# A change to a kernel

A Trainium2 kernel in raw Bass. Each change is traced through the code before it is run; then its result is given, and at the end why.

## The inputs

The reference program's inputs, by name, type and shape:

~~~text
L0_attn_x: float32 [2, 1024, 128]
L0_attn_Wq: float32 [128, 128]
L0_attn_bq: float32 [128]
L0_attn_Wk: float32 [128, 1024]
L0_attn_bk: float32 [1024]
L0_attn_Wv: float32 [128, 1024]
L0_attn_bv: float32 [1024]
L0_attn_Wo: float32 [1024, 128]
L0_attn_bo: float32 [128]
L0_attn_Wc: float32 [8, 64]
L0_ffn_group_centroids: float32 [8, 128]
L0_ffn_expert_centroids: float32 [32, 128]
L0_ffn_bias: float32 [32]
L0_ffn_wg: float32 [32, 128, 256]
L0_ffn_wu: float32 [32, 128, 256]
L0_ffn_wd: float32 [32, 256, 128]
L0_ffn_sg: float32 [128, 256]
L0_ffn_su: float32 [128, 256]
L0_ffn_sd: float32 [256, 128]
~~~

## The kernel

This version passes the check below. Parts that the changes do not touch are left out, as marked.

~~~python
from contextlib import ExitStack
import concourse.bass as bass
from concourse import mybir
F32 = mybir.dt.float32
F32R = mybir.dt.float32r
BF16 = mybir.dt.bfloat16
U32 = mybir.dt.uint32
I32 = mybir.dt.int32
ALU = mybir.AluOpType
ACT = mybir.ActivationFunctionType
AX = mybir.AxisListType
P = 128
B, T, D = 2, 1024, 128
NT = B * T // P
HT = T // P
E, G, K = 32, 8, 4
EG = E // G
KG = G // 2
HID = 256
HC = HID // P
CAP = int(B * T / E * K * 1.25)
PAIR = 2 * CAP
PT = PAIR // P
NPAIR = E // 2
SLOTS = E * CAP
SKIP = 2 * SLOTS
DX = D + 8
X_TOK, X_EXP = D, D + 1
RES = K * B * T
LAYER = 2 * RES
NH, LAT, HD = 16, 64, 8
HG = 4
NG = NH // HG
RW = 32
R0 = RW - 3 * HD
VP = 3 * LAT
SCALE = 1.0 / 8.0
NEG = -1.0e30
LN_FIRST = ((0, HT // 2), (HT // 2, HT))
LN_PART = {(0, 0): 0, (0, 1): 1, (1, None): 2, (2, 0): 3, (2, 1): 4, (3, None): 5, (4, None): 6, (5, 0): 7, (5, 1): 8}
LN_LAST = ((0, HT - 2), (HT - 2, HT))
C_ID, C_TRI, C_CS, C_ONE, C_I8, C_I32 = 0, 128, 256, 384, 512, 520
C_SQ, C_LQ, C_SK, C_LK, C_S2, C_L2, C_EPS = 552, 553, 554, 555, 556, 557, 558
C_TOK, C_EID, C_K, C_N = 560, 576, 581, 585
ROUTES = [(0, 0, HT // 2), (0, HT // 2, HT), (1, 0, HT), (0, 0, HT), (1, 0, HT - 2), (1, HT - 2, HT)]
L1 = 3
CUM_TURN = {0: 0, 1: 1, 2: 2, 4: 3, 5: 4}
LN_TURN = {0: 0, 1: 1, 2: 2, 4: 3, 5: 4}
TC = 256
NCH = T // TC
VISITS = [(0, g, tuple(range(NCH))) for g in range(NG)] + [(1, g, tuple(range(NCH - 1))) for g in range(NG - 1)] +\
    [(1, NG - 1, tuple(range(NCH)))] + [(1, g, (NCH - 1,)) for g in range(NG - 2, -1, -1)]
STEPS = [(v, c, j, p) for v, (b, g, chunks) in enumerate(VISITS) for c in chunks for j in range(2 * c + 1, -1, -1) for p in range(2)]
UNITS = [(v, c) for v, (b, g, chunks) in enumerate(VISITS) for c in chunks]
FIRST = [min(n for n, s in enumerate(STEPS) if s[0] == v) for v in range(len(VISITS))]
HALF = min(n for n, s in enumerate(STEPS) if VISITS[s[0]][0] == 1)
UNIT_FIRST = [min(n for n, s in enumerate(STEPS) if s[:2] == unit) for unit in UNITS]
UNIT_STEP = [max(n for n, s in enumerate(STEPS) if s[:2] == unit) for unit in UNITS]
UNIT_OF = [UNITS.index(s[:2]) for s in STEPS]
DIAG = [n for n, (v, c, j, p) in enumerate(STEPS) if j >= 2 * c]
U_LAST = len(UNITS) - 1
LOADED = [v for v in range(len(VISITS)) if v < 2 or VISITS[v][:2] != VISITS[v - 2][:2]]
LAG = 3
V_LN1, V_X, V_J, V_ROUTE, V_C = 1, 2, 3, NG, NG + 1
COMB_STEPS = (20, 24, 28, 32)
V_LAST = len(VISITS) - 1
TAIL = len(STEPS) + 1000
O_STEPS = [FIRST[V_LAST - 2] + 2 * i for i in range(HT - 2)]
S_STAT, S_ROWS, S_TURN, S_SCORE = FIRST[V_LAST - 1] - 2, FIRST[V_LAST - 1], FIRST[V_LAST - 1] + 1, FIRST[V_LAST] - 1
S_GROUP, S_EXP, S_HOT, S_GATE, S_COUNT = [FIRST[V_LAST] + k for k in (1, 3, 4, 4, 6)]
SCAT_STEPS = list(range(FIRST[V_C] + 10, FIRST[V_C] + 10 + K * HT))
SCAT_LAST = list(range(S_COUNT + 3, len(STEPS) + 5))
def steps_of(b):
    return range(HALF) if b == 0 else range(HALF, len(STEPS))
def step_width(n):
    v, c, j, p = STEPS[n]
    return P if j == 2 * c + 1 else TC
# ... lines 78 to 98 left out
EXTRA = [(O_STEPS[i], ("O", i)) for i in range(HT - 2)] + [(S_TURN, ("Y", 0, 3)), (S_TURN + 1, ("Y", 3, 6)), (S_SCORE, ("S", 4)),
         (S_COUNT, ("C", 4)), (TAIL, ("O", 6)), (TAIL, ("O", 7)), (TAIL, ("Y", 6, 8)), (TAIL, ("S", 5)), (TAIL, ("C", 5))]
PLAIN = [(v, item) for v in range(len(VISITS)) for item in row_items(v)]
N_EARLY = PLAIN.index((0, ("T", 1))) + 1
def row_steps():
    steps, end = [-1] * N_EARLY, 0
    for v, visit in enumerate(VISITS):
        mine = [k for k, (vk, item) in enumerate(PLAIN) if vk == v and k >= N_EARLY]
        last = max(UNIT_FIRST[U] for U, (vu, c) in enumerate(UNITS) if vu == v) - 2
        begin = 0 if v == 0 else max(end, FIRST[v - 1] + 4)
        steps += [begin + i * (last - begin) // len(mine) for i in range(len(mine))]
        end = last
    for U, unit in enumerate(UNITS):
        assert U < 2 or steps[PLAIN.index((unit[0], ("T", U)))] < UNIT_FIRST[U]
    assert steps == sorted(steps)
    return steps
ROWS = sorted([(step, 0, k, *PLAIN[k]) for k, step in enumerate(row_steps())] +
              [(step, 1, k, V_LAST, item) for k, (step, item) in enumerate(EXTRA)])
ROW_STEP = [row[0] for row in ROWS]
ROW_ITEMS = [row[3:] for row in ROWS]
ROW_NUMBER = {item if item[0] != "R" else (v, item): k for k, (v, item) in enumerate(ROW_ITEMS)}
LAST_ROWS = [k for k, step in enumerate(ROW_STEP) if step == TAIL]
def rows_at(step):
    return [k for k, s in enumerate(ROW_STEP) if s == step]
EVAC, RECIP, SCALE_AT, DRAIN = LAG + 1, LAG + 5, LAG + 10, 16
def units_at(step, delay, b):
    return [U for U, s in enumerate(UNIT_STEP) if s + delay == step and VISITS[UNITS[U][0]][0] == b]
LAST = [(0, 1), (1, 3), (3, 6), (6, 8)]
LAST_PE = 6
def loads(v):
    return sum(u <= v and u % 2 == v % 2 for u in LOADED)
def pv_bank(U, a):
    return 4 + 2 * (U % 2) + a
def score_bank(f):
    return {1: 4, 3: 2, 5: 4}.get(f, 6)
def program(nc, x, Wq, bq, WkT, bk, Wv, bv, Wo, bo, WcT, gcen, ecen, ebias, wg, wu, wd, sg, su, sd, consts, out):
    xbuf = nc.dram_tensor("xbuf", [SLOTS, DX], F32).ap()
    ybuf = nc.dram_tensor("ybuf", [RES, D], F32).ap()
    qkbuf = nc.dram_tensor("qkbuf", [B, 2, NH, RW, T], F32).ap()
    x_t = x.rearrange("b (n p) d -> p (b n) d", p=P)
    out_t = out.rearrange("b (n p) d -> p (b n) d", p=P)
    with ExitStack() as ctx:
        def sb(name, shape, dt=F32):
            return ctx.enter_context(nc.sbuf_tensor(name, shape, dt))
        def sem(name):
            return ctx.enter_context(nc.semaphore(name))
        PS = ctx.enter_context(nc.psum_tensor("PS", [P, 8, 512], F32))
        def flat(b0, n):
            return PS[:, b0:b0 + n, :].rearrange("p b n -> p (b n)")
# ... lines 148 to 172 left out
        gd = sb("gd", [P, 2, HT, K])
        ge = sb("ge", [P, 2, HT, K])
        gsum = sb("gsum", [P, HT])
        pos = sb("pos", [P, HT * K])
        over = sb("over", [P, HT * K])
        keep = sb("keep", [P, HT * K])
        slf = sb("slf", [P, HT * K])
        gate = sb("gate", [P, 2, HT * K])
        sidx = sb("sidx", [P, 2, HT * K], I32)
        eid = sb("eid", [P, PT])
        hit = sb("hit", [P, PT, K])
        kth = sb("kth", [P, PT])
        yidx = sb("yidx", [P, 2, PT], I32)
        sgw = sb("sgw", [P, HID])
        suw = sb("suw", [P, HID])
        sdw = sb("sdw", [P, HC, D])
        yg = sb("yg", [P, HT, K, D])
        wv_in = sb("wv_in", [P, NH * LAT])
        wo_in = sb("wo_in", [P, 8, D])
        bk2 = sb("bk2", [P, 8, 2])
        bvc = sb("bvc", [P, 8])
        brow = sb("brow", [1, D])
        Qx = [sb(f"Qx{i}", [P, T], F32R) for i in range(2)]
        Kz = [sb(f"Kz{i}", [P, HG, T], F32R) for i in range(2)]
        mxp = sb("mxp", [P, HT, NCH, HG])
        mxm = sb("mxm", [P, HT, HG])
        M = sb("M", [P, HT, HG, RW])
        pT = sb("pT", [P, 4, 512])
        wq = sb("wq", [P, NH * HD])
        wk = sb("wk", [P, NH * HD])
        qkb = sb("qkb", [P, 2])
        stage = [[sb(f"stage{i}{a}", [P, 512], F32R) for a in range(2)] for i in range(2)]
        den = [sb(f"den{i}", [P, TC]) for i in range(2)]
        rden = [sb(f"rden{i}", [P, 2, TC]) for i in range(2)]
        wcw = pT[:, 0, 0:2 * P - 2 * HD]
        wcT = wcw[:, P - 2 * HD:P].rearrange("p (a d) -> p a d", a=2)
        wq_in = pT[:, 2, 0:P]
        bq2 = pT[0:2, 2, P:2 * P]
        bor = pT[0:1, 2, 2 * P:3 * P]
        cen, cenn = [pT[0:G + E, 3, k * P:(k + 1) * P] for k in range(2)]
        area_o = sb("area_o", [P, HT * NH * LAT])
        area_v = sb("area_v", [P, HT * NH // 2 * VP])
        def parts(area, first, *shapes):
            views, at = [], first
            for shape, pattern, sizes in shapes:
                v = area[:, at:at + shape]
                views.append(v.rearrange(pattern, **sizes) if pattern else v)
                at += shape
            assert at <= area.shape[1]
            return views
        yT = area_o[:].rearrange("p (c t) -> p c t", c=NH // 2)
        vs = area_v[:].rearrange("p (j c k l) -> p j c k l", j=HT, c=NH // 2, k=3)
        def value_and_ones(j, h):
            at = (j * NH // 2 + h // 2) * VP + h % 2 * LAT
            return area_v[:, at:at + P]
        half = ("p (c n) -> p c n", dict(c=HC))
        sil0, sil1, hb0, hb1 = parts(area_v, 8 * HC * 512, *[(HC * 512, *half)] * 4)
        sil, hb = [sil0, sil1], [hb0, hb1]
        hp, = parts(area_o, 2 * HC * 512, (HC * 2 * 3 * P, "p (c a n) -> p c a n", dict(c=HC, a=2)))
        xeT0, xeT1 = parts(area_o, 4 * HC * 512, *[(PAIR, None, None)] * 2)
        xeT = [xeT0, xeT1]
        rows = (PAIR, "p (t d) -> p t d", dict(d=D))
        xrows = (PT * DX, "p (t d) -> p t d", dict(d=DX))
        yo0, yo1 = parts(area_o, 4 * HC * 512 + 2 * PAIR, rows, rows)
        yo = [yo0, yo1]
        yh, = parts(area_o, 0, (HT * K * D, "p (t k d) -> p t k d", dict(t=HT, k=K)))
        wkT, = parts(area_o, 0, (NH * LAT, None, None))
        wide = (2 * HID, "p (a n) -> p a n", dict(a=2))
        deep = (2 * HC * D, "p (a c n) -> p a c n", dict(a=2, c=HC))
        wgt0, wgt1, wut0, wut1, wdt0, wdt1, xe0, xe1 = parts(
            area_v, 0, wide, wide, wide, wide, deep, deep, xrows, xrows)
        wgt, wut, wdt, xe = [wgt0, wgt1], [wut0, wut1], [wdt0, wdt1], [xe0, xe1]
        by_e, by_g = ("p (n e) -> p n e", dict(e=E)), ("p (n e) -> p n e", dict(e=G))
        oh, pc, geq, es, mk, gs = parts(yg[:].rearrange("p t k d -> p (t k d)"), 0, *[(HT * K * E, *by_e)] * 2,
                                        (HT * KG * G, *by_g), *[(HT * E, *by_e)] * 2, (HT * G, *by_g))
        s_const = sem("s_const")
        s_x = [sem(f"s_x{h}") for h in range(4)]
        s_cen = sem("s_cen")
        s_w = sem("s_w")
        s_zero = sem("s_zero")
        s_zero1 = sem("s_zero1")
        s_fill = sem("s_fill")
        s_filly = sem("s_filly")
        s_cst = sem("s_cst")
        s_dve = sem("s_dve")
        s_csq = sem("s_csq")
        s_cn = sem("s_cn")
        s_cnn = sem("s_cnn")
        s_ct = sem("s_ct")
        s_ctc = sem("s_ctc")
        s_wk = sem("s_wk")
        s_ax = sem("s_ax")
        ln_stat = sem("ln_stat")
        ln_std = sem("ln_std")
        xn_ready = sem("xn_ready")
        xnT_ps = sem("xnT_ps")
        xnT_ready = sem("xnT_ready")
        sc_ready = sem("sc_ready")
        sc_read = sem("sc_read")
        sel_ready = sem("sel_ready")
        gd_ready = sem("gd_ready")
        ge_ready = sem("ge_ready")
        cum_ready = sem("cum_ready")
        slot_ready = sem("slot_ready")
        scat = sem("scat")
        sh_gu = sem("sh_gu")
        sh_sil = sem("sh_sil")
        sh_h = sem("sh_h")
        sh_y = sem("sh_y")
        sh_x = sem("sh_x")
        w_in = [sem(f"w_in{j}") for j in range(2)]
        d_in = [sem(f"d_in{j}") for j in range(2)]
        x_in = [sem(f"x_in{j}") for j in range(2)]
        xeT_ps = sem("xeT_ps")
        xeT_sb = sem("xeT_sb")
        gu_ready = sem("gu_ready")
        sil_ready = sem("sil_ready")
        h_ready = sem("h_ready")
        y_ps = sem("y_ps")
        y_sb = sem("y_sb")
        idx_step = sem("idx_step")
        y_begun = sem("y_begun")
        y_out = [sem(f"y_out{j}") for j in range(2)]
        gath = [sem(f"gath{t}") for t in range(HT)]
        gath_h = [sem(f"gath_h{q}") for q in range(len(LAST))]
        term = sem("term")
        total = sem("total")
        last_x = sem("last_x")
        comb = sem("comb")
        v_ps = sem("v_ps")
        v_a = sem("v_a")
        v_ones = sem("v_ones")
        row_ps = sem("row_ps")
        row_done = sem("row_done")
        high_ready = sem("high_ready")
        qk_out = [sem(f"qk_out{j}") for j in range(2)]
        qk_in = [sem(f"qk_in{j}") for j in range(2)]
        qk_const = sem("qk_const")
        qk_half = sem("qk_half")
        m_ready = sem("m_ready")
        st_ready = sem("st_ready")
        exp_done = sem("exp_done")
        pv_done = sem("pv_done")
        den_ready = sem("den_ready")
        y_free = sem("y_free")
        rec_ready = sem("rec_ready")
        rep_done = [sem(f"rep_done{j}") for j in range(2)]
        norm_done = sem("norm_done")
        rep_ps = sem("rep_ps")
        last_norm = sem("last_norm")
        wo_ps = sem("wo_ps")
        wo_x = sem("wo_x")
        s_out = sem("s_out")
        ident = cst[:, C_ID:C_ID + P]
        block = ctx.enter_context(nc.Block())
        N_W = 13 * 16
        @block.sync
        def _(sp):
            def x_in_part(h):
                sp.dma_start(xs[:, 4 * h:4 * h + 4, :], x_t[:, 4 * h:4 * h + 4, :]).then_inc(s_x[h], 16)
            x_in_part(0)
            sp.dma_start(cst[:], consts).then_inc(s_const, 16)
            sp.dma_start(cen[0:G, :], gcen).then_inc(s_cen, 16)
            sp.dma_start(cen[G:G + E, :], ecen).then_inc(s_cen, 16)
            sp.dma_start(ebb[:], ebias.partition_broadcast(P)).then_inc(s_cen, 16)
            for h in range(1, 4):
                x_in_part(h)
            sp.wait_ge(s_zero, 2)
            zt = Kz[0][:].rearrange("p h t -> p (h t)").bitcast(F32)
            zrow = SLOTS * DX // P // 4
            xb_flat = xbuf.rearrange("(p c) d -> p (c d)", p=P)
            for k in range(4):
                sp.dma_start(xb_flat[:, k * zrow:(k + 1) * zrow], zt[:, 0:zrow]).then_inc(s_fill, 16)
            sp.dma_start(sgw[:], sg).then_inc(s_w, 16)
            sp.dma_start(suw[:], su).then_inc(s_w, 16)
            sp.dma_start(sdw[:], sd.rearrange("(c p) d -> p c d", p=P)).then_inc(s_w, 16)
            sp.dma_start(wkT, WkT).then_inc(s_w, 16)
            sp.dma_start(wq_in, Wq).then_inc(s_w, 16)
            sp.dma_start(wv_in[:], Wv).then_inc(s_w, 16)
            sp.dma_start(wo_in[:], Wo.rearrange("(c p) d -> p c d", p=P)).then_inc(s_w, 16)
            for a in range(2):
                sp.dma_start(wcT[a * LAT:(a + 1) * LAT, a, :], WcT).then_inc(s_w, 16)
            sp.dma_start(bq2, bq).then_inc(s_w, 16)
            sp.dma_start(bk2[:], bk).then_inc(s_w, 16)
            sp.dma_start(bvc[:], bv).then_inc(s_w, 16)
            sp.dma_start(bor, bo.rearrange("(a n) -> a n", a=1)).then_inc(s_w, 16)
            yb_flat = ybuf.rearrange("(p c) d -> p (c d)", p=P)
            for k in range(2):
                sp.dma_start(yb_flat[:, k * HG * T:(k + 1) * HG * T], zt).then_inc(s_filly, 16)
            for b in range(B):
                sp.dma_start(qkbuf[b, 0, :, 0:R0, :], Kz[0][:, 1, :].bitcast(F32)).then_inc(qk_const, 16)
                sp.dma_start(qkbuf[b, 1, :, 2:R0, :], Kz[0][0:(R0 - 2) * NH, 1, :].bitcast(F32)).then_inc(qk_const, 16)
                sp.dma_start(qkbuf[b, 1, :, 0:2, :],
                             rden[0][0:4 * NH].rearrange("p a t -> p (a t)")).then_inc(qk_const, 16)
            def pair_in(L, n, j):
                first = isinstance(n, int)
                if first:
                    gate_up_in(n, j)
                    down_in(n, j)
                else:
                    sp.wait_ge(h_ready, n * 4 + (4 * NPAIR * L - 2))
                sp.wait_ge(scat, 64 * 16 * (L + 1))
                sp.dma_start(xe[j], xbuf[bass.ds(n * PAIR, PAIR)].rearrange("(c p) d -> p c d", p=P)).then_inc(x_in[j], 16)
                if not first:
                    gate_up_in(n, j)
                    sp.wait_ge(y_sb, n * 2 + 2 * NPAIR * L)
                    down_in(n, j)
            def gate_up_in(n, j):
                sp.dma_start(wgt[j], wg[bass.ds(n * 2, 2)].rearrange("e p h -> p e h")).then_inc(w_in[j], 16)
                sp.dma_start(wut[j], wu[bass.ds(n * 2, 2)].rearrange("e p h -> p e h")).then_inc(w_in[j], 16)
            def down_in(n, j):
                for a in range(2):
                    sp.dma_start(wdt[j][:, a], wd[bass.ds(n * 2 + a, 1)].rearrange("e (c p) d -> p (e c) d", p=P))\
                        .then_inc(d_in[j], 16)
            def expert_pairs(L):
                for j in range(2):
                    pair_in(L, j, j)
                with sp.Fori(0, NPAIR // 2 - 1) as it:
                    for j in range(2):
                        pair_in(L, it * 2 + (j + 2), j)
            def results(L, H, t):
                if t == 0:
                    for j in range(2):
                        sp.wait_ge(y_out[j], 16 * PT * NPAIR // 2 * (L + 1))
                if 2 * L + H > 0:
                    sp.wait_ge(comb, (2 * L + H - 1) * HT + t + 1)
                tile = H * HT + t
                sp.dma_start(yg[:, t], ybuf[tile * P * K:(tile + 1) * P * K].rearrange("(p k) d -> p k d", k=K))\
                    .then_inc(gath[t], 16)
            expert_pairs(0)
            for t in range(HT):
                results(0, 0, t)
            for t in range(HT):
                results(0, 1, t)
            def projected(k):
                _, b, q, half = ROW_ITEMS[k][1]
                n = 4 * b + 2 * half + q
                cols = slice(512 * half, 512 * half + 512)
                high, low = stage[n % 2]
                sp.wait_ge(row_done, k + 1)
                for r, part in enumerate((high, high, low) if q == 0 else (high, low, high)):
                    sp.dma_start(qkbuf[b, q, :, R0 + HD * r:R0 + HD * r + HD, cols], part[:].bitcast(F32))\
                        .then_inc(qk_out[n % 2], 16)
            def visit_in(v, cols, arrived):
                b, g, chunks = VISITS[v]
                heads = qkbuf[b, :, HG * g:HG * g + HG, :, cols]
                sp.dma_start(Qx[v % 2][:, cols].bitcast(F32), heads[0].rearrange("h r t -> (h r) t")).then_inc(arrived, 16)
                for hh in range(HG):
                    sp.dma_start(Kz[v % 2][RW * hh:RW * hh + RW, hh, cols].bitcast(F32), heads[1, hh]).then_inc(arrived, 16)
            def spread_sums(U):
                sp.wait_ge(rec_ready, U + 1)
                if U >= 2:
                    sp.wait_ge(norm_done, U - 1)
                for hh in range(HG):
                    for a in range(2):
                        first = LAT * (hh % 2) + RW * a
                        sp.dma_start(rden[U % 2][first:first + RW, hh // 2, :], den[U % 2][RW * hh:RW * hh + RW, :])\
                            .then_inc(rep_done[U % 2], 16)
            for h in range(2):
                for k in range(2 * h, 2 * h + 2):
                    projected(k)
                if h == 0:
                    sp.wait_ge(qk_const, 16 * 6)
                    sp.wait_ge(s_zero1, 1)
                    sp.wait_ge(s_fill, 64)
                    sp.wait_ge(s_filly, 32)
                for j in range(2):
                    sp.wait_ge(qk_out[j], 16 * 3 * (h + 1))
                visit_in(0, slice(512 * h, 512 * h + 512), (qk_half, qk_in[0])[h])
            visit_in(1, slice(0, T), qk_in[1])
            for step in range(len(STEPS) + DRAIN):
                for b in range(B):
                    for U in units_at(step, RECIP + 2, b):
                        if U < U_LAST:
                            spread_sums(U)
                for k in rows_at(step):
                    if ROW_ITEMS[k][1][0] == "J":
                        projected(k)
                if step in FIRST[1:-1] and FIRST.index(step) + 1 in LOADED:
                    v = FIRST.index(step) + 1
                    if v == NG:
                        for j in range(2):
                            sp.wait_ge(qk_out[j], 16 * 6 * 2)
                    sp.wait_ge(st_ready, step)
                    visit_in(v, slice(0, T), qk_in[v % 2])
            sp.wait_ge(pv_done, len(STEPS))
            expert_pairs(1)
            for q, (t0, t1) in enumerate(LAST):
                for t in range(2 * q, 2 * q + 2):
                    results(1, 0, t)
                sp.dma_start(yh[:, t0:t1], ybuf[(HT + t0) * P * K:(HT + t1) * P * K]
                             .rearrange("(t p k) d -> p t k d", k=K, p=P)).then_inc(gath_h[q], 16)
            for t in (0, 1, 2, 3, 8, 9, 10, 11, 4, 5, 6, 7, 12, 13, 14, 15):
                if HT <= t < HT + LAST_PE:
                    sp.wait_ge(last_x, t - HT + 1)
                else:
                    sp.wait_ge(comb, NT + 1 + (t if t < HT else t - LAST_PE))
                sp.dma_start(out_t[:, t, :], xs[:, t, :]).then_inc(s_out, 16)
            sp.wait_ge(s_out, 16 * NT)
        @block.gpsimd
        def _(pool):
            def zero_k(k, done):
                nc.gpsimd.memset(Kz[k][:].rearrange("p h t -> p (h t)").bitcast(F32), 0.0).then_inc(done, 1)
            zero_k(0, s_zero)
            def scatter(L, H, lo, hi):
                pool.wait_ge(s_fill, 16 * 4)
                for t in range(lo, hi):
                    for k in range(K):
                        scatter_one(L, H, t, k)
            def scatter_one(L, H, t, k):
                for f, route in enumerate(ROUTES):
                    if k == 0 and (L, H, t) == (f >= L1, *route[:2]):
                        pool.wait_ge(slot_ready, f + 1)
                pool.indirect_dma_start(
                    xbuf[:, :], bass.IndirectOffsetOnAxis(ap=sidx[:, H, t * K + k:t * K + k + 1], axis=0),
                    xn[:, H * HT + t, :], None, bounds_check=SLOTS - 1, oob_is_err=False).then_inc(scat, 16)
            def heads(b):
                for N in steps_of(b):
                    for U in units_at(N, SCALE_AT, b):
                        if U < U_LAST:
                            scale(U)
                    scatter_some(N)
                for step in range(steps_of(b)[-1] + 1, steps_of(b)[-1] + 1 + DRAIN):
                    for U in units_at(step, SCALE_AT, b):
                        if U < U_LAST:
                            scale(U)
                    scatter_some(step)
            def scatter_some(step):
                for H, steps in enumerate((SCAT_STEPS, SCAT_LAST)):
                    if step in steps:
                        tk = steps.index(step)
                        scatter_one(1, H, tk // K, tk % K)
            def scale(U):
                g, c = VISITS[UNITS[U][0]][1], UNITS[U][1]
                pool.wait_ge(y_free, 2 * (U + 1))
                pool.wait_ge(rep_done[U % 2], 16 * 2 * HG * (U // 2 + 1))
                y = yT[:, 2 * g:2 * g + 2, c * TC:(c + 1) * TC]
                nc.gpsimd.tensor_tensor(y, y, rden[U % 2][:], ALU.mult).then_inc(norm_done, 1)
            def results(L):
                pool.wait_ge(s_filly, 32)
                if L:
                    pool.wait_ge(comb, NT)
                with pool.Fori(0, NPAIR // 2) as it:
                    for j in range(2):
                        for a, tiles in enumerate(((0, 1), (2, 3, 4))):
                            pool.wait_ge(y_sb, it * 4 + (2 * NPAIR * L + 2 * j + a + 3))
                            pool.sem_inc(y_begun, 1)
                            for t in tiles:
                                pool.indirect_dma_start(
                                    ybuf[:, :], bass.IndirectOffsetOnAxis(ap=yidx[:, j, t:t + 1], axis=0),
                                    yo[j][:, t, :], None, bounds_check=RES - 1, oob_is_err=False).then_inc(y_out[j], 16)
            scatter(0, 0, 0, HT)
            scatter(0, 1, 0, HT)
            zero_k(1, s_zero1)
            results(0)
            nc.gpsimd.memset(vs[:, :, :, 1, :], 1.0).then_inc(v_ones, 1)
            for b in range(B):
                heads(b)
            for tk in range(len(SCAT_LAST), K * HT):
                scatter_one(1, 1, tk // K, tk % K)
            results(1)
        @block.scalar
        def _(act):
            act.wait_ge(s_const, 16)
            n_tables = [0]
            def load_table(function):
                nc.scalar.activation(table[:, n_tables[0]:n_tables[0] + 1], cst[0:1, C_ONE:C_ONE + 1], function)
                n_tables[0] += 1
            def ln_std_dev(r, part=None):
                a, b = LN_FIRST[part] if r in (0, 2) else LN_LAST[part] if r == 5 else (0, HT)
                if not part or r == 5:
                    load_table(ACT.Sqrt)
                act.wait_ge(ln_stat, LN_PART[r, part] + 1)
                nc.scalar.activation(std[:, a:b], mv[:, a:b, 1], ACT.Sqrt, bias=cst[:, C_EPS:C_EPS + 1])
                nc.scalar.activation(dev[:, a:b], mv[:, a:b, 1], ACT.Sqrt, scale=float(D)).then_inc(ln_std, 1)
            def centroid_norm():
                act.wait_ge(s_csq, 1)
                nc.scalar.activation(csq[:, 1:2], csq[:, 0:1], ACT.Sqrt).then_inc(s_cn, 1)
            def ln_scaled(r, H, halves=(0, 1)):
                for q in halves:
                    act.wait_ge(xnT_ps, 2 * LN_TURN[r] + q + 1)
                    nc.scalar.activation(xnT[:, H * T + 512 * q:H * T + 512 * q + 512], PS[:, q, :], ACT.Copy)\
                        .then_inc(xnT_ready, 1)
            def gates(f):
                H, a, b = ROUTES[f]
                load_table(ACT.Exp)
                act.wait_ge(gd_ready, f + 1)
                nc.scalar.activation(ge[:, H, a:b], gd[:, H, a:b], ACT.Exp).then_inc(ge_ready, 1)
            def shared(L):
                load_table(ACT.Silu)
                for q in range(4):
                    silu_rows(L, q)
            def silu_rows(L, q):
                for c in range(HC):
                    n = 8 * L + 2 * q + c
                    act.wait_ge(sh_gu, n + 1)
                    if n >= 4:
                        act.wait_ge(sh_h, n - 3)
                    nc.scalar.activation(sil[q % 2][:, c, :], PS[:, 2 + c, :], ACT.Silu).then_inc(sh_sil, 1)
            def last_part():
                silu_rows(1, 0)
                ln_std_dev(5, 1)
                silu_rows(1, 1)
                gates(5)
                load_table(ACT.Silu)
                for q in (2, 3):
                    silu_rows(1, q)
            def experts(L):
                turned(L, 0, 0)
                two_pairs(L, 0)
                with act.Fori(0, NPAIR // 2 - 2) as it:
                    two_pairs(L, it + 1)
                two_pairs(L, NPAIR // 2 - 1)
            def turned(L, it, j):
                act.wait_ge(xeT_ps, it * 2 + (NPAIR * L + j + 1))
                nc.scalar.activation(xeT[j][:], flat(0, 2)[:, 0:PAIR], ACT.Copy).then_inc(xeT_sb, 1)
            def two_pairs(L, it):
                for j in range(2):
                    for a in range(2):
                        for c in range(HC):
                            act.wait_ge(gu_ready, it * 8 + (4 * NPAIR * L + 4 * j + 2 * a + c + 1))
                            act.wait_ge(h_ready, it * 8 + (4 * NPAIR * L + 4 * j + 2 * a + c + 1))
                            nc.scalar.activation(sil[a][:, c, 0:CAP], PS[:, 2 + c, 0:CAP], ACT.Silu).then_inc(sil_ready, 1)
                        if a == 0 and not (isinstance(it, int) and it and j):
                            turned(L, it + j, 1 - j)
            def high_part(k):
                _, b, q, half = ROW_ITEMS[k][1]
                n = 4 * b + 2 * half + q
                act.wait_ge(row_ps, k + 1)
                if n >= 2:
                    act.wait_ge(qk_out[n % 2], 16 * 3 * (n // 2))
                nc.scalar.activation(stage[n % 2][0][:], PS[:, k % 2, :], ACT.Identity, bias=qkb[:, q:q + 1]).then_inc(high_ready, 1)
            def sums(U, p):
                act.wait_ge(pv_done, UNIT_STEP[U] + 1)
                if U >= 2:
                    act.wait_ge(rep_done[U % 2], 16 * 2 * HG * (U // 2))
                for a in range(2):
                    hh = 2 * p + a
                    ins = nc.scalar.activation(den[U % 2][RW * hh:RW * hh + RW, :],
                                               PS[LAT * (1 - a):LAT * (1 - a) + RW, pv_bank(U, a), TC * p:TC * p + TC], ACT.Copy)
                ins.then_inc(den_ready, 1)
            def latents(U, a):
                g, c = VISITS[UNITS[U][0]][1], UNITS[U][1]
                act.wait_ge(pv_done, UNIT_STEP[U] + 1)
                lanes = slice(LAT * a, LAT * a + LAT)
                nc.scalar.activation(yT[lanes, 2 * g:2 * g + 2, c * TC:(c + 1) * TC],
                                     PS[lanes, pv_bank(U, a), :].rearrange("p (c t) -> p c t", c=2), ACT.Copy).then_inc(y_free, 1)
            def unit_out(step, b):
                for part in range(4):
                    for U in units_at(step, EVAC + part, b):
                        if part < 2:
                            sums(U, part)
                        else:
                            latents(U, part - 2)
            def values(b, tiles):
                if b:
                    act.wait_ge(wo_ps, HT)
                for j in tiles:
                    if b and j == 2:
                        ln_std_dev(4)
                    if b and j == 4:
                        ln_scaled(4, 0)
                    act.wait_ge(v_ps, HT * b + j + 1)
                    nc.scalar.activation(vs[:, j, :, 0:3:2, :],
                                         flat(4 + 2 * (j % 2), 2).rearrange("p (c k l) -> p c k l", k=2, l=LAT),
                                         ACT.Copy).then_inc(v_a, 1)
# ... lines 639 to 697 left out
        def _(dve):
            n_dve = [0]
            def link(ins):
                n_dve[0] += 1
                ins.then_inc(s_dve, 1)
                dve.wait_ge(s_dve, n_dve[0])
# ... lines 704 to 711 left out
            nc.vector.memset(st[:], 0.0)
            nc.vector.memset(mv[:], 0.0).then_inc(h_ready, 2)
            nc.vector.memset(rn[:], 0.0).then_inc(y_sb, 2)
            nc.vector.memset(den[0][:], 0.0).then_inc(y_ps, 2)
            nc.vector.memset(gsum[:], 0.0)
            link(nc.vector.memset(mxm[:], 0.0))
            def halves():
                dve.wait_ge(s_const, 16)
                nc.vector.tensor_copy(identb[:], ident)
                nc.vector.tensor_copy(trib[:], cst[:, C_TRI:C_TRI + P])
                nc.vector.tensor_copy(onesb[:], cst[:, C_ONE:C_ONE + P])
                link(nc.vector.tensor_copy(causS[:], cst[:, C_CS:C_CS + P]))
                nc.vector.memset(gsum[:], 0.0).then_inc(s_cst, 1)
            def centroid_squares():
                dve.wait_ge(s_cen, 48)
                link(tt(cenn[:], cen[:], cen[:], ALU.mult))
                nc.vector.tensor_reduce(csq[:, 0:1], cenn[:], AX.X, ALU.add).then_inc(s_csq, 1)
            def centroids():
                dve.wait_ge(s_cn, 1)
                link(ts(csq[:, 2:3], csq[:, 1:2], 1e-12, None, ALU.max))
                link(nc.vector.reciprocal(csq[:, 3:4], csq[:, 2:3]))
                ts(cenn[:], cen[:], csq[:, 3:4], None, ALU.mult).then_inc(s_cnn, 1)
            def fold():
                dve.wait_ge(s_w, N_W)
                dve.wait_ge(s_wk, 1)
                ts(wq[:], wq_in, SCALE, None, ALU.mult)
                nc.vector.tensor_copy(wk[:], PS[:, 6, 0:P])
                ts(qkb[:, 0:1], PS[:, 7, 2 * P:2 * P + 1], SCALE, None, ALU.mult)
                nc.vector.tensor_copy(qkb[:, 1:2], PS[:, 7, 2 * P + 1:2 * P + 2])
                nc.vector.tensor_copy(brow[:], PS[0:1, 7, P:2 * P]).then_inc(s_ax, 1)
            def ln(r, H):
                if r != 5:
                    ln_stats(H, 0, HT)
                ln_spread(r, None, 0, HT)
                ln_rows(r, H, None, 0, HT)
            def ln_half(h):
                ln_stats(0, *LN_FIRST[h])
                ln_spread(2, h, *LN_FIRST[h])
                ln_rows(2, 0, h, *LN_FIRST[h])
            def ln_stats(H, a, b):
                for t in range(a, b):
                    ins = nc.vector.bn_stats(st[:, t, :], xs[:, H * HT + t, :])
                link(ins)
            def ln_spread(r, part, a, b):
                for t in range(a, b):
                    ins = nc.vector.bn_aggr(mv[:, t, :], st[:, t, :])
                ins.then_inc(ln_stat, 1)
            def ln_rows(r, H, part, a, b):
                dve.wait_ge(ln_std, LN_PART[r, part] + 1)
                link(nc.vector.reciprocal(rstd[:, a:b], std[:, a:b]))
                link(tt(rn[:, a:b], dev[:, a:b], rstd[:, a:b], ALU.mult))
                link(ts(rn[:, a:b], rn[:, a:b], 1e-12, None, ALU.max))
                nc.vector.reciprocal(rn[:, a:b], rn[:, a:b])
                if r >= 2:
                    dve.wait_ge(scat, 64 * 16)
                for t in range(a, b):
                    ts(xn[:, H * HT + t, 0:D], xs[:, H * HT + t, :], mv[:, t, 0:1], rstd[:, t:t + 1], ALU.subtract, ALU.mult)\
                        .then_inc(xn_ready, 1)
# ... lines 770 to 820 left out
            def route_experts(f):
                H, a, b = ROUTES[f]
                n = b - a
                for t in range(a, b):
                    ins = nc.vector.max(v8[:, t, :], mk[:, t, :])
                link(ins)
                tt(gd[:, H, a:b], v8[:, a:b, 0:K], v8[:, a:b, 0:1].broadcast_to([P, n, K]), ALU.subtract).then_inc(gd_ready, 1)
                for t in range(a, b):
                    ins = nc.vector.max_index(i8[:, t, :], v8[:, t, :], mk[:, t, :])
                link(ins)
                link(nc.vector.tensor_copy(eif[:, a:b], i8[:, a:b, 0:K]))
            def route_hot(f):
                H, a, b = ROUTES[f]
                n = b - a
                link(tt(oh[:, a * K:b * K], cst[:, C_I32:C_I32 + E].unsqueeze(1).broadcast_to([P, n * K, E]),
                        eif[:, a:b].rearrange("p t k -> p (t k)").unsqueeze(2).broadcast_to([P, n * K, E]), ALU.is_equal))
                with nc.allow_low_precision("zeros and ones"):
                    nc.vector.tensor_reduce(sel[:, H * HT + a:H * HT + b, :], oh[:, a * K:b * K].rearrange("p (t k) e -> p t e k", k=K),
                                            AX.X, ALU.add).then_inc(sel_ready, 1)
# ... lines 840 to 861 left out
            def shared(L):
                for q in range(4):
                    hidden_rows(L, q)
                    if q:
                        shared_x(L, q - 1)
                shared_x(L, 3)
            def hidden_rows(L, q):
                for c in range(HC):
                    n = 8 * L + 2 * q + c
                    dve.wait_ge(sh_sil, n + 1)
                    if n >= 4:
                        dve.wait_ge(sh_y, (n - 4) // 2 + 1)
                    tt(hb[q % 2][:, c, :], sil[q % 2][:, c, :], PS[:, 4 + c, :], ALU.mult).then_inc(sh_h, 1)
            def shared_x(L, q):
                dve.wait_ge(sh_y, 4 * L + q + 1)
                xq = xs[:, 4 * q:4 * q + 4, :].rearrange("p t d -> p (t d)")
                stt(xq, PS[:, 6 + q % 2, :], 0.5, xq, ALU.mult, ALU.add).then_inc(sh_x, 1)
            def result_rows(L, it, j):
                def step(i):
                    return it * 8 + (4 * NPAIR * L + 4 * j + i)
                dve.wait_ge(x_in[j], it * 16 + (16 * NPAIR // 2 * L + 16))
                tt(hit[:], xe[j][:, :, X_EXP:X_EXP + K], eid[:].unsqueeze(2).broadcast_to([P, PT, K]), ALU.is_equal)\
                    .then_inc(idx_step, 1)
                dve.wait_ge(idx_step, step(1))
                ts(eid[:], eid[:], 2.0, None, ALU.add)
                tt(hit[:], hit[:], cst[:, C_K:C_K + K].unsqueeze(1).broadcast_to([P, PT, K]), ALU.mult).then_inc(idx_step, 1)
                dve.wait_ge(idx_step, step(2))
                nc.vector.tensor_reduce(kth[:], hit[:], AX.X, ALU.add).then_inc(idx_step, 1)
                dve.wait_ge(idx_step, step(3))
                if L or not isinstance(it, int) or it:
                    dve.wait_ge(y_out[j], it * (16 * PT) + 16 * PT * NPAIR // 2 * L)
                stt(yidx[:, j, :], kth[:], float(LAYER * (L + 1)), xe[j][:, :, X_TOK], ALU.add, ALU.subtract)\
                    .then_inc(idx_step, 1)
                dve.wait_ge(idx_step, step(4))
            def experts(L):
                nc.vector.memset(hp[:, :, 0, CAP:3 * P], 0.0)
                nc.vector.memset(hp[:, :, 1, 0:3 * P - CAP], 0.0)
                link(nc.vector.tensor_copy(eid[:], cst[:, C_EID:C_EID + PT]))
                two_pairs(L, 0)
                with dve.Fori(0, NPAIR // 2 - 1) as it:
                    two_pairs(L, it + 1)
                result_copy(L, NPAIR // 2 - 1, 1, 1)
            def two_pairs(L, it):
                for j in range(2):
                    result_rows(L, it, j)
                    products(L, it, j, 0)
                    if j:
                        result_copy(L, it, 0, 1)
                    elif not isinstance(it, int):
                        result_copy(L, it - 1, 1, 1)
                    products(L, it, j, 1)
                    result_copy(L, it, j, 0)
            def products(L, it, j, a):
                first = (3 * P - CAP) * a
                for c in range(HC):
                    dve.wait_ge(sil_ready, it * 8 + (4 * NPAIR * L + 4 * j + 2 * a + c + 1))
                    if c == 0:
                        dve.wait_ge(y_ps, it * 4 + (2 * NPAIR * L + 2 * j + a) + 1)
                    tt(hp[:, c, a, first:first + CAP], sil[a][:, c, 0:CAP], PS[:, 4 + c, 0:CAP], ALU.mult).then_inc(h_ready, 1)
            def result_copy(L, it, j, a):
                dve.wait_ge(y_ps, it * 4 + (2 * NPAIR * L + 2 * j + a + 3))
                ya = PS[:, 6 + a, 0:3 * D].rearrange("p (t d) -> p t d", d=D)
                if a == 0:
                    nc.vector.tensor_copy(yo[j][:, 0:2, :], ya[:, 0:2, :])
                    nc.vector.tensor_copy(yo[j][0:64, 2, :], ya[0:64, 2, :]).then_inc(y_sb, 1)
                else:
                    nc.vector.tensor_copy(yo[j][64:P, 2, :], ya[64:P, 0, :])
                    nc.vector.tensor_copy(yo[j][:, 3:5, :], ya[:, 1:3, :]).then_inc(y_sb, 1)
            def combine(L, H):
                for t0 in range(0, HT, 4):
                    combine_part(L, H, t0, 4)
                dve.wait_ge(comb, HT * (2 * L + H + 1))
            def combine_part(L, H, t0, n):
                combine_tiles(H, yg, range(t0, t0 + n), lambda t: dve.wait_ge(gath[t], 16 * (2 * L + H + 1)))
# ... lines 936 to 950 left out
            def low_part(k):
                _, b, q, half = ROW_ITEMS[k][1]
                n = 4 * b + 2 * half + q
                dve.wait_ge(high_ready, n + 1)
                stt(stage[n % 2][1][:], PS[:, k % 2, :], qkb[:, q:q + 1], stage[n % 2][0][:].bitcast(F32), ALU.add, ALU.subtract)\
                    .then_inc(row_done, 1)
            def row_max(Gi, k):
                _, i, c, w, hp, last = ROW_ITEMS[k][1]
                dve.wait_ge(row_ps, k + 1)
                nc.vector.tensor_reduce(mxp[:, i, c, 2 * hp:2 * hp + 2], PS[:, k % 2, 0:2 * w].rearrange("p (h w) -> p h w", h=2),
                                        AX.X, ALU.max).then_inc(row_done, 1)
                if last:
                    dve.wait_ge(row_done, k + 1)
                    max_parts(i // 2)
            def max_parts(c):
                two = slice(2 * c, 2 * c + 2)
                link(nc.vector.tensor_reduce(mxm[:, two], mxp[:, two].rearrange("p i c h -> p i h c"), AX.X, ALU.max))
                link(ts(M[:, two, :, 0].bitcast(F32R), mxm[:, two], -1.0, None, ALU.mult))
                stt(M[:, two, :, 1].bitcast(F32R), mxm[:, two], -1.0, M[:, two, :, 0], ALU.mult, ALU.subtract)\
                    .then_inc(m_ready, 1)
            def q_with_max(k):
                v, c = UNITS[ROW_ITEMS[k][1][1]]
                dve.wait_ge(row_ps, k + 1)
                q = Qx[v % 2][:, c * TC:(c + 1) * TC]
                tt(q, PS[:, k % 2, 0:TC], q.bitcast(F32), ALU.add).then_inc(row_done, 1)
            def ln1_half(k):
                h = ROW_ITEMS[k][1][1]
                dve.wait_ge(row_ps, k + 1)
                nc.vector.tensor_copy(xnT[:, T + 512 * h:T + 512 * h + 512], PS[:, k % 2, :]).then_inc(row_done, 1)
# ... lines 980 to 1005 left out
            def invert(U, half):
                dve.wait_ge(den_ready, 2 * U + 2)
                part = den[U % 2][:, P * half:P * half + P]
                ins = nc.vector.reciprocal(part, part)
                if half:
                    ins.then_inc(rec_ready, 1)
            def inverses(step, b):
                for half in range(2):
                    for U in units_at(step, RECIP + half, b):
                        invert(U, half)
# ... lines 1016 to 1034 left out
            def last_stats(part):
                dve.wait_ge(row_done, ROW_NUMBER["O", LN_LAST[part][1] - 1] + 1)
                ln_stats(1, *LN_LAST[part])
                ln_spread(5, part, *LN_LAST[part])
            def last_norms():
                g, c = VISITS[UNITS[U_LAST][0]][1], UNITS[U_LAST][1]
                dve.wait_ge(rep_ps, 1)
                dve.wait_ge(y_free, 2 * (U_LAST + 1))
                y = yT[:, 2 * g:2 * g + 2, c * TC:(c + 1) * TC]
                tt(y, y, PS[:, pv_bank(U_LAST, 0), :].rearrange("p (c t) -> p c t", c=2), ALU.mult).then_inc(last_norm, 1)
# ... lines 1045 to 1063 left out
            def out_rows(b):
                for i in range(HT):
                    add_x(b, i)
                dve.wait_ge(wo_x, HT * (b + 1))
            def add_x(b, i):
                dve.wait_ge(wo_ps, HT * b + i + 1)
                xt = xs[:, HT * b + i, :]
                tt(xt, PS[:, 2 + i % 2, 0:D], xt, ALU.add).then_inc(wo_x, 1)
# ... lines 1072 to 1106 left out
        def _(pe):
            mm = nc.tensor.matmul
            def ln(r, H):
                for q in range(2):
                    ln_half(r, H, q)
            def ln_half(r, H, q):
                for t in range(4):
                    tile = 4 * q + t
                    pe.wait_ge(xn_ready, HT * r + tile + 1)
                    ins = nc.tensor.transpose(PS[:, q, t * P:(t + 1) * P], xn[:, H * HT + tile, 0:D], ident)
                ins.then_inc(xnT_ps, 1)
            def scores(f, r):
                H, a, b = ROUTES[f]
                pe.wait_ge(xnT_ready, 2 * LN_TURN[r] + (1 if b < HT else 2))
                for t in range(a, b):
                    c0 = (H * HT + t) * P
                    ins = mm(PS[:, score_bank(f), t * (G + E):(t + 1) * (G + E)], xnT[:, c0:c0 + P], cenT[:], start=True, stop=True)
                ins.then_inc(sc_ready, 1)
# ... lines 1125 to 1127 left out
                def cols(a, b):
                    return PS[:, score_bank(f) + 1, a * E:b * E] if bank is None else PS[:, bank, a * E:b * E]
# ... lines 1130 to 1137 left out
            def shared(L):
                for q in range(4):
                    gate_up_rows(L, q)
                    if q:
                        down_rows(L, q - 1)
                down_rows(L, 3)
            def down_rows(L, q):
                pe.wait_ge(sh_h, 8 * L + 2 * q + 2)
                if q >= 2:
                    pe.wait_ge(sh_x, 4 * L + q - 1)
                for c in range(HC):
                    for t in range(4):
                        ins = mm(PS[:, 6 + q % 2, t * D:(t + 1) * D], hb[q % 2][:, c, t * P:(t + 1) * P], sdw[:, c, :],
                                 start=(c == 0 and t == 0), stop=(c == HC - 1), skip_group_check=True)
                ins.then_inc(sh_y, 1)
            def gate_up_rows(L, q):
                for c in range(HC):
                    n = 8 * L + 2 * q + c
                    if q:
                        pe.wait_ge(sh_h, n - 1)
                    rhs = xnT[:, 512 * q:512 * q + 512]
                    mm(PS[:, 2 + c, :], sgw[:, c * P:(c + 1) * P], rhs, start=True, stop=True)
                    mm(PS[:, 4 + c, :], suw[:, c * P:(c + 1) * P], rhs, start=True, stop=True).then_inc(sh_gu, 1)
# ... lines 1161 to 1184 left out
            def replicate():
                pe.wait_ge(rec_ready, U_LAST + 1)
                pe.wait_ge(y_free, 2 * (U_LAST + 1))
                for p in range(2):
                    for a in range(2):
                        row = RW * (2 * p + a)
                        ins = mm(PS[LAT * a:LAT * a + LAT, pv_bank(U_LAST, 0), TC * p:TC * p + TC],
                                 ident[:, row:row + 1].broadcast_to([P, LAT]), den[U_LAST % 2][:],
                                 start=(p == 0), stop=True, skip_group_check=True)
                ins.then_inc(rep_ps, 1)
            def experts(L):
                pe.wait_ge(sh_x, 4 * L + 4)
                turn(L, 0, 0)
                two_pairs(L, 0)
                with pe.Fori(0, NPAIR // 2 - 2) as it:
                    two_pairs(L, it + 1)
                two_pairs(L, NPAIR // 2 - 1)
                down(L, NPAIR // 2 - 1, 1, 1)
            def turn(L, it, j):
                pe.wait_ge(x_in[j], it * 16 + (16 * NPAIR // 2 * L + 16))
                for t in range(PT):
                    ins = nc.tensor.transpose(flat(0, 2)[:, t * P:(t + 1) * P], xe[j][:, t, 0:D], ident)
                ins.then_inc(xeT_ps, 1)
            def two_pairs(L, it):
                for j in range(2):
                    pe.wait_ge(w_in[j], it * 32 + (32 * NPAIR // 2 * L + 32))
                    pe.wait_ge(xeT_sb, it * 2 + (NPAIR * L + j + 1))
                    gate_up(L, it, j, 0)
                    if j:
# ... lines 1214 to 1218 left out
                    gate_up(L, it, j, 1)
                    pe.wait_ge(d_in[j], it * 32 + (32 * NPAIR // 2 * L + 32))
                    down(L, it, j, 0)
            def gate_up(L, it, j, a):
                rhs = xeT[j][:, a * CAP:(a + 1) * CAP]
                for c in range(HC):
                    pe.wait_ge(h_ready, it * 8 + (4 * NPAIR * L + 4 * j + 2 * a + c + 1))
                    mm(PS[:, 2 + c, 0:CAP], wgt[j][:, a, c * P:(c + 1) * P], rhs, start=True, stop=True)
                    mm(PS[:, 4 + c, 0:CAP], wut[j][:, a, c * P:(c + 1) * P], rhs, start=True, stop=True)\
                        .then_inc(gu_ready, 1)
            def down(L, it, j, a):
                pe.wait_ge(y_sb, it * 4 + (2 * NPAIR * L + 2 * j + a + 1))
                for t in range(3):
                    for c in range(HC):
                        if t == 0:
                            pe.wait_ge(h_ready, it * 8 + (4 * NPAIR * L + 4 * j + 2 * a + c + 3))
                        ins = mm(PS[:, 6 + a, t * D:(t + 1) * D], hp[:, c, a, t * P:(t + 1) * P], wdt[j][:, a, c, :],
                                 start=(t == 0 and c == 0), stop=(c == HC - 1), skip_group_check=True)
                ins.then_inc(y_ps, 1)
            def value_half(b, j, c):
                if j >= 2 and c == 0:
                    pe.wait_ge(v_a, HT * b + j - 1)
                ins = mm(PS[:, 4 + 2 * (j % 2) + c, :], xnT[:, (HT * b + j) * P:(HT * b + j + 1) * P],
                         wv_in[:, 512 * c:512 * c + 512], start=True, stop=True)
                if c:
                    ins.then_inc(v_ps, 1)
            def value_tile(b, j):
                value_half(b, j, 0)
                value_half(b, j, 1)
# ... lines 1248 to 1279 left out
            def project(k, b, q, half):
                if b:
                    pe.wait_ge(row_done, ROW_NUMBER[("X", 1)] + 1)
                mm(PS[:, k % 2, :], (wq, wk)[q][:], xnT[:, b * T + 512 * half:b * T + 512 * half + 512],
                   start=True, stop=True).then_inc(row_ps, 1)
# ... lines 1285 to 1297 left out
            def max_rows(k, U):
                c = UNITS[U][1]
                pe.wait_ge(m_ready, U + 1)
                for a in range(2):
                    ins = nc.tensor.transpose(PS[:, k % 2, a * P:(a + 1) * P], M[:, 2 * c + a].rearrange("p h r -> p (h r)"), ident)
                ins.then_inc(row_ps, 1)
# ... lines 1304 to 1318 left out
            def pv(N):
                v, c, j, p = STEPS[N]
                w = step_width(N)
                U = UNIT_OF[N]
                if N in UNIT_FIRST and U >= 2:
                    pe.wait_ge(y_free, 2 * (U - 1))
                pe.wait_ge(exp_done, N + 1)
                for a in range(2):
                    h = VISITS[v][1] * HG + 2 * p + a
                    ins = mm(PS[:, pv_bank(U, a), (p + 1) * TC - w:(p + 1) * TC], value_and_ones(j, h), pT[:, N % 4, a * w:(a + 1) * w],
                             start=(N in UNIT_FIRST), stop=(j == 0), skip_group_check=True)
                ins.then_inc(pv_done, 1)
            def heads(b):
                steps = steps_of(b)
                for N in steps:
                    s_cols(N)
                    if N - LAG in steps:
                        pv(N - LAG)
                    for k in rows_at(N):
                        row_item(k)
                for N in steps[-LAG:]:
                    pv(N)
            def out_rows(b):
                pe.wait_ge(exp_done, steps_of(b)[-1] + 1)
                for i in range(HT):
                    out_proj(b, i)
                pe.wait_ge(wo_x, HT * (b + 1))
            def out_proj(b, i):
                n = HT * b + i
                if i >= 2:
                    pe.wait_ge(wo_x, n - 1)
                out_row(PS[:, 2 + i % 2, 0:D], b, i).then_inc(wo_ps, 1)
            def out_early(k):
                _, i = ROW_ITEMS[k][1]
                o = PS[:, k % 2, 0:D]
                mm(o, cst[0:1, C_ONE:C_ONE + P], brow[:], start=True, stop=False)
                for c in range(2, 8):
                    mm(o, yT[:, c, i * P:(i + 1) * P], wo_in[:, c, :], start=False, stop=False)
            def out_late(k):
                _, i = ROW_ITEMS[k][1]
                for c in range(2):
                    ins = mm(PS[:, k % 2, 0:D], yT[:, c, i * P:(i + 1) * P], wo_in[:, c, :], start=False, stop=(c == 1))
                ins.then_inc(row_ps, 1)
            def out_row(o, b, i):
                pe.wait_ge(norm_done, max(U for U, (v, c) in enumerate(UNITS) if VISITS[v][0] == b and c == i // 2) + 1)
                mm(o, cst[0:1, C_ONE:C_ONE + P], brow[:], start=True, stop=False)
                for c in range(8):
                    ins = mm(o, yT[:, c, i * P:(i + 1) * P], wo_in[:, c, :], start=False, stop=(c == 7))
                return ins
# ... lines 1368 to 1438 left out
_INS = ['L0_attn_x', 'L0_attn_Wq', 'L0_attn_bq', 'L0_attn_Wk', 'L0_attn_bk', 'L0_attn_Wv', 'L0_attn_bv', 'L0_attn_Wo',
# ... lines 1440 to 1463 left out
def layouts(inputs):
    import numpy as np
    a = {n: np.asarray(inputs[n]) for n in _INS[1:10]}
    pairs = NH * LAT // P
    return {
        'L0_attn_bq': np.stack([a['L0_attn_bq']] * 2),
        'L0_attn_Wk': a['L0_attn_Wk'].T.reshape(pairs, P, D).transpose(1, 0, 2).reshape(P, -1),
        'L0_attn_bk': np.stack([a['L0_attn_bk'].reshape(pairs, P).T] * 2, axis=2),
        'L0_attn_bv': a['L0_attn_bv'].reshape(pairs, P).T,
        'L0_attn_Wc': a['L0_attn_Wc'].T,
    }
def kernel(**inputs):
# ... lines 1476 to 1482 left out
    for name in _INS:
        a = _np.ascontiguousarray(laid.get(name, inputs[name]))
        arrays[f"in_{name}_dram"] = a
        args.append(nc.dram_tensor(f"in_{name}_dram", a.shape, _mybir.dt.from_np(a.dtype), kind="ExternalInput").ap())
    arrays["in_consts_dram"] = shape_constants()
    args.append(nc.dram_tensor("in_consts_dram", (P, C_N), _mybir.dt.float32, kind="ExternalInput").ap())
    args.append(nc.dram_tensor("out_0_dram", (B, T, D), _mybir.dt.float32, kind="ExternalOutput").ap())
# ... lines 1490 to 1493 left out
~~~

## The check

Each version is built for the chip and then run in the instruction-level simulator with its race detector on. The run must end, and the outputs must be finite and agree with the reference within bounds. A version can fail by a data race, a semaphore race, a deadlock, NaN or inf, wrong values, a read of memory that it has not written, or a refusal by the build. The simulator fills memory that was never written with NaN and refuses most reads of bytes that still belong to an earlier tile.

## Change 1, to the kernel above

~~~diff
--- before.py
+++ after.py
@@ -370,10 +370,11 @@
                     gate_up_in(n, j)
                     down_in(n, j)
                 else:
-                    sp.wait_ge(h_ready, n * 4 + (4 * NPAIR * L - 2))
+                    sp.wait_ge(idx_step, n * 4 + (4 * NPAIR * L - 4))
                 sp.wait_ge(scat, 64 * 16 * (L + 1))
                 sp.dma_start(xe[j], xbuf[bass.ds(n * PAIR, PAIR)].rearrange("(c p) d -> p c d", p=P)).then_inc(x_in[j], 16)
                 if not first:
+                    sp.wait_ge(h_ready, n * 4 + (4 * NPAIR * L - 2))
                     gate_up_in(n, j)
                     sp.wait_ge(y_sb, n * 2 + 2 * NPAIR * L)
                     down_in(n, j)
~~~

### Trace

1. The diff has two hunks, both in `pair_in` on the SP queue.
   - The wait before the load of `xe[j]` changes from `h_ready` >= 4n + 64L - 2 to `idx_step` >= 4n + 64L - 4 (`NPAIR` is 16).
   - The old `h_ready` wait moves below that load, in front of `gate_up_in`. Buffers touched are `xe[j]`, `wgt[j]`, `wut[j]` and `wdt[j]`; the semaphores of the two edited waits are `idx_step` and `h_ready`, and the load of `xe[j]` raises `x_in[j]`.

2. Weight side. `h_ready` starts at 2 from `memset(mv...).then_inc(h_ready, 2)` and gains 4 per pair. For n=2, L=0 the moved wait is 6, which means all four products of pair 0. Those products wait `sil_ready`, which follows `gu_ready`, so the gate and up matmuls of pair 0 have read `wgt[0]` and `wut[0]`. The load of `wdt` still waits `y_sb`. The last trip, n=15, waits 58 = 2 + 4*14, covering pairs 0 to 13. The weight side keeps its order.

3. Count of the new wait. `result_rows` increments `idx_step` four times per pair: the `is_equal`, the `mult`, the reduce and the `stt`. For n=2, L=0 the threshold is 4, all four steps of pair 0. For n=8 it is 28, pairs 0 to 6, and the slot's previous holder is pair 6. For n=15 it is 56, pairs 0 to 13. In L=1, n=2 it is 68 = 64 + 4. The fourth step is the `stt` that reads `xe[j][:, :, X_TOK]`, and the first reads `X_EXP`. Every Vector read of the old `xe[j]` is therefore finished.

4. Can this wait deadlock? Pair n-2's `result_rows` needs its own `x_in[j]` and `y_out[j]` from older results. Neither depends on the load of pair n, so no cycle forms here.

5. `xe[j]` has another reader: `turn` on the tensor engine, `nc.tensor.transpose(flat(0, 2)[...], xe[j][:, t, 0:D], ident)`, five transposes that end in `xeT_ps`. Does `idx_step` for pair n-2 imply that pair n-2 was transposed?
   Middle trip, n=8, old pair 6: before `result_rows` of pair 6, Vector ran `products` of pair 5 with a=1, which waited `sil_ready`. In scalar's `two_pairs`, `turned(L, it + j, 1 - j)` for pair 6 stands after the a=0 activations of pair 5 and before the a=1 ones, and it waits `xeT_ps`. The Trainium skill's PSUM page states that the ScalarE queue is strict FIFO, and that wait precedes the a=1 activations, so the transposes of pair 6 are done. The chain closes for this trip, even though some lines of tensor's `two_pairs` are left out.
   n=3, old pair 1, closes the same way: the a=1 activations of pair 0 follow `turned(L, 0, 1)`.

6. First trip, n=2, old pair 0. Vector's `experts` does two memsets and the `eid` copy, then `two_pairs(L, 0)` calls `result_rows(L, 0, 0)` first. Its waits are `x_in[0]` >= 16 and its own `idx_step` 1 to 4. The `y_out` wait is skipped for L=0, `it`=0. No `products` or `result_copy` of this phase has run, so Vector has waited on nothing that follows `turn(L, 0, 0)`.
   The tensor engine waits `sh_x` >= 4 and the same `x_in[0]` >= 16, then begins its five transposes. Both engines start from the same arrival and run independently. `idx_step` can reach 4 with the transposes pending.

7. Does another SP wait close it? Before the n=2 load, SP issued pairs 0 and 1, which have no consumer wait, only `scat` >= 1024. For n=2 that `scat` threshold is already met. Then `sp.dma_start(xe[j], xbuf[...])` writes `xe[0]`. The moved `h_ready` >= 6, which would have implied the transposes through `gu_ready` and `xeT_sb`, now comes after this DMA. The overview page warns that engines run in parallel and synchronize only through semaphores; the DMA's latency is no ordering.

8. L=1 repeats the gap: n=2 waits `idx_step` >= 68, and `result_rows(1, 0, 0)` waits `x_in[0]` and old `y_out` counts, neither of which covers `turn(1, 0, 0)`.

9. Could `x_in[0]` be met by the wrong increments? The n=2 DMA is issued only after Vector saw 16 there, so the 16 waited by `turn` comes from the first load alone. That suspicion closes.

10. Weighing: counts, weights and Vector reads hold, and steady-state trips are ordered through `xeT_ps` and `sil_ready`. The n=2 load into `xe[0]` has no order against the tensor engine's reads of pair 0, on every schedule. The forecast is that the race detector reports this write against the transposes' read, a data race in the first expert phase; wrong values are less likely to appear first.

Verdict before the run: it fails with a data race (chance of passing: 7 in 100).

### Result

The version failed with a data race.

~~~text
RaceCondition: Single-core race (core 0)
WRITE(area_v) without proper synchronization with prior op READ(area_v) which is PE instruction #136, but this WRITE is only synchronized with PE instructions through #135. The current op is SDMA packets on HWDGE queue of SP (qSPDynamicHW) engines 0,1,2,3,4,5,6,7,8,9,10,11,12,13,14,15 (#43 on engine 0).
Prior Instruction I-5730 :  PE Matmult wait:S[x_in0]>=16 out=[dt.float32@PS_set:[[4096, 128], [1, 128]]] in=[dt.float32@cst_set:[[585, 128], [1, 128]], dt.float32@area_v_set+3072:[[12288, 128], [1, 128]]] start_tensor_calc=True stop_tensor_calc=True is_transpose=True tile_size=(128, 128) tile_position=(0, 0) 
Current Instruction I-119 :  SP DMACopy out=[dt.float32@area_v_set+3072:[[12288, 128], [136, 5], [1, 136]], R64[SP_bcreg0_lo:SP_bcreg0_hi]] in=[dt.float32@xbuf_set:R[SP_tmp_117][[136, 128], [17408, 5], [1, 136]], R64[SP_bcreg0_lo:SP_bcreg0_hi]] queue=qSPDynamicHW mode=Copy oob_is_err=True cce_op=AluOpType.bypass single_packet=False ant_dge_precooked=True  update:S[x_in0]+=16
~~~

## Trying a fix

Step 6 of the trace found this fault. The write I-119 is the load into `xe[0]`, at `area_v` offset 3072. The read I-5730, PE #136, is a transpose in `turn`, waiting only `x_in0` >= 16. A repair must supply a wait on `xeT_ps`.

~~~diff
--- before.py
+++ after.py
@@ -372,4 +372,5 @@
                 else:
                     sp.wait_ge(idx_step, n * 4 + (4 * NPAIR * L - 4))
+                    sp.wait_ge(xeT_ps, n + (NPAIR * L - 1))
                 sp.wait_ge(scat, 64 * 16 * (L + 1))
                 sp.dma_start(xe[j], xbuf[bass.ds(n * PAIR, PAIR)].rearrange("(c p) d -> p c d", p=P)).then_inc(x_in[j], 16)
~~~

Pair n - 2 brings `xeT_ps` to n + 16L - 1: 1 for n=2 and 17 for n=2 in the second phase. The wait thus covers its five transposes, while `idx_step` covers the Vector reads. Those transposes need no load of pair n, so no cycle appears. Later increments follow on the same tensor queue, after the counted ones. The remaining risks are one more loop expression on SP and the left-out lines around `turn`; both look small. Chance of passing: 93 in 100.

The patched version passed the check.

The run confirms the added wait; the patched version was not run on a chip. It cures the fault: `idx_step` covers Vector's reads and `xeT_ps` the transposes, with no wait for the products of pair n - 2. It gives up only a load ahead of the transposes of pair n - 2, the slot's previous holder, which was never safe. "A repair must supply a wait on `xeT_ps`" is too narrow: `xeT_sb` follows `xeT_ps` in `turned` and would also cover them.

## Why change 1 failed

A refill needs an order after every engine's reads of the old contents, and at n=2 `idx_step` >= 4 proves only Vector's. In the first kernel `h_ready` >= 6 at n=2 covered both readers: pair 0's products follow `sil_ready`, `gu_ready`, `xeT_sb` and `xeT_ps`, hence all five transposes, and stand in Vector's code after its own `xe` reads.

A chip could be harmed: the overview page of the Trainium skill says engines run in parallel and synchronize only through semaphores, so the DMA may replace rows not yet transposed. How often this would happen was not measured.

The trace in hindsight. The forecast was right. Step 6 decided it, and step 7 showed that no other SP wait closes the gap. The message confirms the buffer and the reader. One small slip, in step 1: "The diff has two hunks" is wrong, since the printed diff has one `@@` hunk with two edits. The other numbers recount: 6 and 58 for the weight wait, 4, 28, 56 and 68 for `idx_step`. Step 5 notes tensor's left-out lines but closes on scalar's printed `turned`. Step 8's case, n=2 at L=1, was not reported by the failing run; in the patched version its `xeT_ps` threshold is 17 = 16 + 1, so `turn(1, 0, 0)` is covered too.

To carry over. When a refill's wait is moved to another semaphore, list every engine that reads the buffer and check that the waits before the refill together imply each one's reads, above all on the first trip, where steady-state chains through earlier iterations do not yet exist.
